# A change to a kernel

A Trainium2 kernel in raw Bass for eight cores. Each change is traced through the code before it is run; then its result is given, and at the end why.

## The inputs

From the reference program:

~~~python
kernel_name = 'mk_decoder_preln_d2_seqx_r8_25a1ff'
~~~

The reference program's inputs, by name, type and shape, before any split over the cores:

~~~text
x: float32 [16, 256, 128]
ctx_1024: float32 [16, 64, 128]
itok_BxSx64_0_2047: int32 [16, 256, 64]
mask_Bx1xSxS2_fk1: float32 [16, 1, 256, 64]
L0_attn_Wkv: float32 [128, 2048]
L0_attn_bkv: float32 [2048]
L0_attn_Wq: float32 [128, 1024]
L0_attn_bq: float32 [1024]
L0_attn_Wp: float32 [1024, 128]
L0_attn_bp: float32 [128]
L0_xattn_W_q: float32 [128, 128]
L0_xattn_W_kv_down: float32 [128, 128]
L0_xattn_W_kv_up: float32 [256, 128]
L0_xattn_W_out: float32 [128, 128]
L0_ffn_ln_scale: float32 [128]
L0_ffn_ln_bias: float32 [128]
L0_ffn_gate_w: float32 [8, 128]
L0_ffn_Wg: float32 [8, 128, 256]
L0_ffn_Wu: float32 [8, 128, 256]
L0_ffn_Wd: float32 [8, 256, 128]
L0_ffn_sWg: float32 [128, 256]
L0_ffn_sWu: float32 [128, 256]
L0_ffn_sWd: float32 [256, 128]
L1_attn_f_in_w: float32 [644, 128]
L1_attn_f_conv_w: float32 [384, 4]
L1_attn_f_conv_b: float32 [384]
L1_attn_f_dt_bias: float32 [4]
L1_attn_f_A_log: float32 [4]
L1_attn_f_Dp: float32 [4]
L1_attn_f_norm_w: float32 [256]
L1_attn_f_out_w: float32 [128, 256]
L1_attn_b_in_w: float32 [644, 128]
L1_attn_b_conv_w: float32 [384, 4]
L1_attn_b_conv_b: float32 [384]
L1_attn_b_dt_bias: float32 [4]
L1_attn_b_A_log: float32 [4]
L1_attn_b_Dp: float32 [4]
L1_attn_b_norm_w: float32 [256]
L1_attn_b_out_w: float32 [128, 256]
L1_xattn_W_q: float32 [128, 1024]
L1_xattn_W_k: float32 [128, 1024]
L1_xattn_W_v: float32 [128, 1024]
L1_xattn_W_o: float32 [1024, 128]
L1_ffn_gate_w: float32 [128, 8]
L1_ffn_gate_b: float32 [8]
L1_ffn_expert_w: float32 [8, 128, 128]
L1_ffn_expert_b: float32 [8, 128]
~~~

## The kernel

This version passes the check below. Parts that the changes do not touch are left out, as marked.

~~~python
from contextlib import ExitStack
import concourse.bass as bass
from concourse import mybir
F32 = mybir.dt.float32
F32R = mybir.dt.float32r
I32 = mybir.dt.int32
BF16 = mybir.dt.bfloat16
ALU = mybir.AluOpType
ACT = mybir.ActivationFunctionType
AX = mybir.AxisListType.X
LN_EXP = "natural_log_exp_and_others"
NCORES = 8
P = 128
BALL, S, D = 16, 256, 128
B = BALL // NCORES
U = S // P
# ... lines 17 to 20 left out
class Scope:
    def __init__(self, nc, stack, prefix, sems):
        self.nc, self.stack, self.prefix, self.sems = nc, stack, prefix, sems
    def sb(self, name, shape, dt=F32):
        return self.stack.enter_context(self.nc.sbuf_tensor(f"{self.prefix}_{name}", shape, dt))
    def ps(self, name, shape, dt=F32):
        return self.stack.enter_context(self.nc.psum_tensor(f"{self.prefix}_{name}", shape, dt))
    def sem(self, name):
        self.sems.append(self.nc.alloc_semaphore(f"{self.prefix}_{name}"))
        return self.sems[-1]
def bcast(ap, n, where):
    return ap.unsqueeze(where).to_broadcast(list(ap.shape[:where]) + [n] + list(ap.shape[where:]))
# ... lines 33 to 36 left out
def keep_busy(pe, out, operand, n):
    for _ in range(n):
        pe.matmul(out, operand, operand, start=True, stop=True)
class NormSems:
    def __init__(self, m):
        self.counted, self.inverted, self.eps_ready = m.sem("counted"), m.sem("inverted"), m.sem("eps_ready")
# ... lines 43 to 46 left out
class Norm:
# ... lines 48 to 57 left out
    def count(self, dve, x, t):
        dve.bn_stats(self.stats[:, t, :], x).then_inc(self.sems.counted, 1)
    def finish(self, dve):
        dve.wait_ge(self.sems.counted, self.base + self.n)
        for t in range(self.n):
            dve.bn_aggr(self.mv[:, t, :], self.stats[:, t, :]).then_inc(self.sems.counted, 1)
    def invert(self, act):
        if self.nth == 1:
            act.wait_ge(self.sems.eps_ready, 1)
        act.wait_ge(self.sems.counted, self.base + 2 * self.n)
        act.activation(self.ln[:, :], self.mv[:, :, 1], ACT.Ln, bias=self.sems.eps[:, 0:1]).then_inc(self.sems.inverted, 1)
        act.wait_ge(self.sems.inverted, 2 * self.nth - 1)
        act.activation(self.rstd[:, :], self.ln[:, :], ACT.Exp, scale=-0.5).then_inc(self.sems.inverted, 1)
# ... lines 71 to 74 left out
class Weights:
# ... lines 76 to 85 left out
    def wait(self, eng, group):
        eng.wait_ge(self.loaded[group], 16 * len(self.groups[group]))
# ... lines 88 to 103 left out
def row_counter(b, m, w, bias):
# ... lines 105 to 109 left out
    step, counted, logged = m.sem("index_step"), m.sem("rows_counted"), m.sem("logged")
    named = count[:, :, :, :].rearrange("p t g r -> p t (g r)")[:, :, 0:K]
    def count_rows(dve):
        w.wait(dve, "idx")
# ... lines 114 to 127 left out
        dve.scalar_tensor_tensor(idx[:, :], groups[:, :], -float(PACK), idx[:, :], ALU.mult, ALU.add).then_inc(step, 1)
        dve.wait_ge(step, 8)
        dve.tensor_scalar(wrap[:, :], idx[:, :], 1.0, float(2**BITS - 1), ALU.is_equal, ALU.mult).then_inc(step, 1)
        dve.tensor_scalar(idx[:, :], idx[:, :], 2.0, float(4**BITS - 1), ALU.is_equal, ALU.mult).then_inc(step, 1)
        dve.wait_ge(step, 10)
# ... lines 133 to 139 stand in the diff
        for g in range(BATCH):
            dve.scalar_tensor_tensor(hits[:, g, :, :].rearrange("p t k -> p (t k)"), groups[:, :], float(BATCH * n + g), unit[:, :],
                                     ALU.is_equal, ALU.mult).then_inc(step, 1)
    def sum_groups(dve, n):
        dve.wait_ge(step, 11 + (BATCH + 1) * n + BATCH)
        dve.tensor_reduce(packed[:, BATCH * n : BATCH * n + BATCH, :], hits[:, :, :, :], AX, ALU.add).then_inc(step, 1)
    def unpack(dve):
# ... lines 147 to 156 left out
        dve.tensor_scalar(log, named, 1.0, None, ALU.max).then_inc(counted, 1)
        dve.tensor_scalar(bias[:, :, :], named, 0.0, NEVER, ALU.is_equal, ALU.mult).then_inc(counted, 1)
    def take_logs(act):
        act.wait_ge(counted, 1)
        act.activation(log, log, ACT.Ln).then_inc(logged, 1)
    def finish_bias(dve):
        dve.wait_ge(logged, 1)
        dve.wait_ge(counted, 2)
        dve.tensor_tensor(bias[:, :, :], bias[:, :, :], log, ALU.add).then_inc(counted, 1)
        dve.wait_ge(counted, 3)
    return count_rows, find_groups, sum_groups, unpack, take_logs, finish_bias, counted
class ExpertHalves:
# ... lines 169 to 184 left out
    def scale_gate(self, dve):
        self.w.wait(dve, "ge")
        dve.tensor_copy(self.lnb_rows[:, :], bcast(self.w["ge_bias"][:, 0], P, 1)).then_inc(self.gate_prep, 1)
# ... lines 188 to 198 left out
    def turn(self, pe, ident, bank, u):
        pe.wait_ge(self.xn_ready, B * u + B)
        for b in range(B):
            mm = pe.transpose(bank[:, P * b : P * b + P], self.xn[:, B * u + b, :], ident[:, :])
        mm.then_inc(self.xn_turned, 1)
    def copy_turned(self, act, bank, u):
        some = slice(B * P * u, B * P * u + B * P)
        act.wait_ge(self.xn_turned, u + 1)
        act.activation(self.xT[:, 0, some], bank[:, 0 : B * P], ACT.Copy).then_inc(self.xT_high, 1)
        act.activation(self.xnT[:, some], bank[:, 0 : B * P], ACT.Copy).then_inc(self.xnT_ready, 1)
# ... lines 209 to 213 left out
    def copy_high(self, act, i):
        n, some = self.parts[i]
        act.activation(self.halves[n][:, 0, some, :], self.raw[n][:, some, :], ACT.Copy).then_inc(self.high, 1)
# ... lines 217 to 220 left out
class CrossContext:
    H, HD = 16, 64
    HP = H // 2
    SCALE = 1.0 / HD**0.5
    def __init__(self, keep, w):
        self.w = w
        self.keyed = keep.sb("keyed", [D, B, self.H, K])
        self.valued = keep.sb("valued", [P, B, self.HP, D])
        self.mask_halves = keep.sb("mask_halves", [P, 2, NT, K], F32R)
        self.ident = keep.sb("ident_rounded", [P, P], F32R)
    def begin(self, m, banks):
        self.blocks = {n: m.sb(f"{n}_blocks", [P, B, self.HP, 2, K]) for n in ("key", "value")}
# ... lines 233 to 236 left out
    def scale_mask(self, pool):
        self.w.wait(pool, "xa")
# ... lines 239 to 244 left out
        pool.tensor_copy(self.ident[:, :], self.w["ident"][:, :]).then_inc(self.mask_low, 1)
    def project(self, pe, which):
        if which == "value":
            pe.wait_ge(self.block_ready, 4)
        else:
            self.w.wait(pe, "xa")
        weight = self.w["xa_wk" if which == "key" else "xa_wv"]
        for c in range(self.HP):
# ... lines 253 to 267 left out
        bank = self.banks[j % 2]
# ... lines 269 to 279 left out
    def copy_folded(self, act, j):
        act.wait_ge(self.fold_mm, j + 1)
        bank = self.banks[j % 2]
        if j < 4:
            op = act.activation(self.keyed[:, :, 4 * j : 4 * j + 4, :].rearrange("p b (c e) k -> p c b (e k)", c=2),
                                bank[:, :].rearrange("p (c b k) -> p c b k", c=2, b=B), ACT.Copy, scale=self.SCALE)
        else:
            b, half = (j - 4) // 2, (j - 4) % 2
            op = act.activation(self.valued[:, b, 4 * half : 4 * half + 4, :], bank[:, :].rearrange("p (c d) -> p c d", d=D), ACT.Copy)
        op.then_inc(self.folded, 1)
class SelfBuffers:
    H, HD = 16, 64
    HP, Q = H // 2, B * H
    PP = P // BALL
    NALL = S // PP
    HT = NALL // U
    def __init__(self, nc, sems):
        H, HP, Q, HT, NALL = self.H, self.HP, self.Q, self.HT, self.NALL
        with ExitStack() as stack:
            m = Scope(nc, stack, "sa", sems)
            with ExitStack() as until_folded:
                folded = Scope(nc, until_folded, "sa", sems)
                self.wqT, self.wkT = folded.sb("wqT", [P, HP, D]), folded.sb("wkT", [P, HP, D])
            self.mh = m.sb("m_heads", [D, 4, 4, D])
            with ExitStack() as until_turned:
                self.xn = Scope(nc, until_turned, "sa", sems).sb("xn", [P, NT, D])
            self.yT = m.sb("yT", [D, U, B, P])
            self.qbias = m.sb("q_bias", [D, H])
            self.one = m.sb("one", [1, P])
            self.idle = m.sb("idle_operand", [P, P])
            self.ccol = m.sb("const_column", [D, 1])
# ... lines 311 to 315 left out
            self.xallT = m.sb("x_all_T", [D, NALL, P])
            self.shifted = m.sb("shifted", [P, 2 * HT, BALL])
            self.rowmax = m.sb("rowmax", [P, 2 * HT])
            self.rowsum = m.sb("rowsum", [P, 2 * HT])
            self.rinv = m.sb("rinv", [P, 2 * HT])
# ... lines 321 to 328 stand in the diff
    def __init__(self, keep):
        self.keys = keep.sb("keys", [P, B, self.H, K])
        self.vals = keep.sb("vals", [P, B, self.HP, self.VW])
        self.cT = keep.sb("cT", [P, B, 2, K])
        self.kT = keep.sb("kT", [P, B, K])
def attentions(nc, block, stack, x, ident, w, sems, own_norm, all_norm, ga_norms, next_norms, bias, sa, gathered, halves, cross):
    H, HD, HP, Q, PP, NALL, HT = sa.H, sa.HD, sa.HP, sa.Q, sa.PP, sa.NALL, sa.HT
    NCH = len(all_norm)
# ... lines 337 to 339 left out
    m = Scope(nc, stack, "sa", sems)
    xall, xallT, xnT, ah, mh, qk, yT = sa.xall, sa.xallT, sa.xnT, sa.ah, sa.mh, sa.qk, sa.yT
    wqT, wkT, one, idle, ccol, qbias = sa.wqT, sa.wkT, sa.one, sa.idle, sa.ccol, sa.qbias
    spread, probsT, shifted, probs = sa.spread, sa.probsT, sa.shifted, sa.probs
    rowmax, rowsum, rinv = sa.rowmax, sa.rowsum, sa.rinv
    oT = qk[:, :, :, :, :].rearrange("d s b h e -> d (s b h e)").rearrange("d (b h s) -> d b h s", b=B, h=H)
    count_rows, find_groups, sum_groups, unpack_counts, take_logs, finish_bias, counted = row_counter(sa.counter, m, w, bias)
    IN = HT // 2
    banks = m.ps("banks", [P, 8, 512])
    psum_bank = [banks[:, n, :] for n in range(8)]
    own_ready, own_turned, own_high, own_low = (m.sem(n) for n in ("own_ready", "own_turned", "own_high", "own_low"))
    a_mm, a_high, a_low, qbias_mm, qbias_ready = (m.sem(n) for n in ("a_mm", "a_high", "a_low", "qbias_mm", "qbias_ready"))
    ccol_mm, ccol_ready, q_mm, q_ready, m_mm, m_ready = (m.sem(n) for n in ("ccol_mm", "ccol_ready", "q_mm", "q_ready", "m_mm", "m_ready"))
    xn_ready, xn_pool, xn_turned, xallT_ready, zeroed = (m.sem(n) for n in ("xn_ready", "xn_pool", "xn_turned", "xallT_ready", "zeroed"))
# ... lines 354 to 360 stand in the diff
    o_banks = [[(0, 1, 2, 3), (6, 7, 4, 0)], [(2, 3, 4, 5), (6, 7, 0, 2)]]
    y_bank, turned_bank = [1, 3], [6, 1]
    Q_BANKS = ((4, 5, 0, 1), (0, 1, 2))
    M_BANKS = (3, 0, 1, 2)
    CCOL_BANK = CTX_BANK = 5
    VAL_BANK = 3
    def q_bank(u, n):
        return psum_bank[Q_BANKS[u][n % len(Q_BANKS[u])]]
    def m_bank(n):
        return psum_bank[M_BANKS[n]]
    def place(h):
        return 2 * (h // 2 // 4) + h % 2, h // 2 % 4
    heads = sorted(range(H), key=place)
    def o_view(u, half, k):
        at = P * u + PP * IN * half
        return oT[:, :, :, at : at + PP * IN].rearrange("d b h (i k e) -> d k (b h) i e", k=PP // 2, e=2)[:, k, :, :, :]
    def o_bank(u, half, k):
        return psum_bank[o_banks[u][half][k]].rearrange("d (i e q) -> d q i e", e=2, q=Q)
    OWN_TILES = 5
    def normalise(eng, n, tiles, ready):
        for g in tiles:
            tile = xall[:, CT * n + g, :]
            all_norm[n].tile(eng, tile, tile, g).then_inc(ready, 1)
    GH, GD, GP, VW = gathered.H, gathered.HD, gathered.HP, gathered.VW
# ... lines 385 to 399 left out
    ps_m, ps_o = psum_bank[2], psum_bank[6]
    ps_ctx = psum_bank[CTX_BANK][:, 0 : B * K].rearrange("p (b k) -> p b k", b=B)
    ps_k = psum_bank[CTX_BANK][:, 128 : 128 + B * K].rearrange("p (b k) -> p b k", b=B)
    ps_v = psum_bank[VAL_BANK][:, 0 : B * D].rearrange("p (b d) -> p b d", b=B)
    halves.begin(g)
    cross.begin(g, [psum_bank[3], psum_bank[7]])
    ctx_mm, ctx_ready, key_mm, key_ready = (g.sem(n) for n in ("ctx_mm", "ctx_ready", "key_mm", "key_ready"))
# ... lines 407 to 414 left out
    def _(sp):
        w.start(sp, "own")
        w.start(sp, "sa_bq")
        for n in range(2):
            half = slice(HP // 2 * n, HP // 2 * n + HP // 2)
# ... lines 420 to 423 left out
        for name in ("sa_vp", "idx", "ga"):
            w.start(sp, name)
        sp.wait_ge(attended, 2)
        for name in ("ge", "xa", "gd", "ss", "te"):
            w.start(sp, name)
    @block.gpsimd
    def _(pool):
# ... lines 431 to 451 stand in the diff
        for b in range(B):
            pool.tensor_tensor(keys[:, b, :, :], bcast(kT[:, b, :], GH, 1), bcast(hmask[:, :], K, 2), ALU.mult).then_inc(keys_ready, 1)
        cross.scale_mask(pool)
    @block.tensor
    def _(pe):
        pe.wait_ge(idle_ready, 1)
        keep_busy(pe, psum_bank[7][:, 0:P], idle[:, :], 14)
        w.wait(pe, "own")
        pe.wait_ge(own_ready, NT)
        for t in range(NT):
            mm = pe.transpose(psum_bank[5][:, P * t : P * t + P], sa.xn[:, t, :], ident[:, :])
        mm.then_inc(own_turned, 1)
        keep_busy(pe, psum_bank[7][:, 0:P], idle[:, :], 4)
        w.wait(pe, "sa_bq")
        bq = w["sa_bq"]
        def fold_queries(half):
            pe.wait_ge(qk_loaded[half], 32)
            for i in range(4):
                for n in (2 * half, 2 * half + 1):
# ... lines 471 to 473 left out
                    mm = pe.matmul(psum_bank[bank][:, P * at : P * at + P], wqT[r : r + HD, c, :], wkT[r : r + HD, c, :], start=True, stop=True)
            mm.then_inc(a_mm, 2)
        def query_bias(some):
            for c in some:
                mm = pe.matmul(psum_bank[6][:, 2 * c : 2 * c + 2], wkT[:, c, :], bq[:, c, :], start=True, stop=True)
# ... lines 479 to 481 left out
        def turn(j):
# ... lines 483 to 486 left out
            if j >= 2:
                pe.wait_ge(xallT_ready, j - 1)
            else:
                pe.wait_ge(qbias_ready, 1)
            for i in range(4):
                mm = pe.transpose(psum_bank[x_bank[j % 2]][:, P * i : P * i + P], xall[:, 4 * j + i, :], ident[:, :])
            mm.then_inc(xn_turned, 1)
        def queries(u, some):
            for n in some:
                at_bank, at = place(heads[n])
                back = len(Q_BANKS[u])
                pe.wait_ge(a_low, at_bank + 1 if u == 0 else 4)
                if u == 0 and n in (2, 3):
                    pe.wait_ge(a_low, n - 1)
                elif n >= back:
                    pe.wait_ge(q_ready, H * u + n - back + 1)
                elif u:
                    pe.wait_ge(q_ready, H)
                product(pe, q_bank(u, n)[:, 0 : B * P], lambda half: ah[:, half, at_bank, at, :],
                        lambda half: xnT[:, half, B * P * u : B * P * u + B * P]).then_inc(q_mm, 1)
        wvT, wp, bv, bp = w["sa_wvT"], w["sa_wp"], w["sa_bv"], w["sa_bp"]
        def fold_values(pair):
            w.wait(pe, "sa_vp")
            pe.wait_ge(a_low, 4)
            pe.wait_ge(q_ready, U * H)
            for i in range(4):
                for n in (2 * pair, 2 * pair + 1):
                    h = heads[4 * n + i]
                    r, c = HD * (h % 2), h // 2
                    at_bank, at = place(h)
# ... lines 517 to 525 stand in the diff
                    for e in range(2):
                        s2, i_all = PP // 2 * (HT * u + i) + k, HT * u + i
                        mm = pe.matmul(psum_bank[s_bank[u]][Q * k : Q * k + Q, BALL * (2 * i + e) : BALL * (2 * i + e) + BALL],
                                       qk[:, s2, :, :, e].rearrange("d b h -> d (b h)"),
                                       xallT[:, i_all, BALL * (2 * k + e) : BALL * (2 * k + e) + BALL],
                                       start=True, stop=True, skip_group_check=True)
            return mm
        pe.wait_ge(own_low, 1)
        for n in range(4):
# ... lines 535 to 545 stand in the diff
        pe.wait_ge(q_ready, H)
        pe.wait_ge(xallT_ready, 4)
        queries(1, [3, 4])
        scores(0, [0, 1, 2])
        queries(1, [5, 6])
        scores(0, [3, 4])
        queries(1, [7, 8])
        scores(0, [5, 6])
        turn(4)
        turn(5)
        queries(1, [9, 10])
        scores(0, [7, 8, 9])
        queries(1, [11, 12])
        scores(0, [10, 11])
        queries(1, [13, 14])
# ... lines 561 to 572 stand in the diff
                if i == 0 and half == 0:
                    pe.wait_ge(probsT_ready, u + 1)
                    if u:
                        pe.wait_ge(o_copied, 7)
                        pe.wait_ge(key_ready, 1)
                        pe.wait_ge(val_ready, 1)
                    else:
                        pe.wait_ge(m_ready, 4)
                if i == 0 and half == 1:
                    pe.wait_ge(o_copied, 8 * u + 1)
                for k in range(4):
                    rows, i_u = slice(2 * BALL * k, 2 * BALL * k + 2 * BALL), IN * half + i
                    mm = pe.matmul(psum_bank[o_banks[u][half][k]][:, 2 * Q * i : 2 * Q * i + 2 * Q], xall[rows, HT * u + i_u, :],
                                   probsT[rows, u, i_u, :], start=True, stop=True)
            if i == IN - 1:
                mm.then_inc(attended, 1)
        def project(u, some):
            pe.wait_ge(o_copied, 2 * 4 * (u + 1))
            y = psum_bank[y_bank[u]][:, 0 : B * P]
            for n in some:
                at_bank, at = place(heads[n])
                mm = pe.matmul(y, mh[:, at_bank, at, :], oT[:, :, heads[n], P * u : P * u + P], start=(n == 0), stop=(n == H - 1))
            if n == H - 1:
                mm.then_inc(projected, 1)
        def turn_y(u):
            pe.wait_ge(y_copied, u + 1)
            for b in range(B):
                mm = pe.transpose(psum_bank[turned_bank[u]][:, D * b : D * b + D], yT[:, u, b, :], ident[:, :])
            mm.then_inc(y_turned, 1)
        def latent():
            w.wait(pe, "ga")
            pe.wait_ge(soft, 8)
            pe.matmul(ps_ctx, w["ga_downT"][:, :], w["ctxT"][:, :], start=True, stop=True).then_inc(ctx_mm, 1)
        def keys_values():
            pe.wait_ge(ctx_ready, 2)
            pe.matmul(ps_k, w["ga_upT"][:, 0:D], cT[:, :, 0, :], start=True, stop=True).then_inc(key_mm, 1)
            for b in range(B):
                mm = pe.matmul(ps_v[:, b, :], cT[:, b, :, :].rearrange("p e k -> p (e k)"), w["ga_upT"][:, D : 2 * D], start=True, stop=True)
            mm.then_inc(val_mm, 1)
        def turn_x(u):
            pe.wait_ge(gxn_ready, B * u + B)
            for b in range(B):
                mm = pe.transpose(ps_m[:, 256 + P * b : 256 + P * b + P], gxn[:, B * u + b, :], ident[:, :])
# ... lines 616 to 621 left out
        def gather_scores(n):
# ... lines 623 to 625 left out
            else:
                pe.wait_ge(o_copied, 4 * 4)
# ... lines 628 to 634 left out
        def turn_probs(n, half):
# ... lines 636 to 641 left out
            for c in range(4 * half, 4 * half + 4):
                mm = pe.transpose(ps_p[:, c, :], gprobs[:, n % 2, P * c : P * c + P], ident[:, :])
# ... lines 644 to 654 left out
        def turn_o(u):
# ... lines 656 to 658 left out
            for b in range(B):
                mm = pe.transpose(ps_m[:, P * b : P * b + P], go[:, b, :], ident[:, :])
            mm.then_inc(o_turned, 1)
        def gather_project(u):
            pe.wait_ge(oT_ready, u + 1)
            for b in range(B):
# ... lines 665 to 676 stand in the diff
                attend(1, 0, range(2 * n - 8, 2 * n - 6))
            if 8 <= n < 12:
                attend(1, 1, range(2 * n - 16, 2 * n - 14))
        for n in range(H):
            project(1, [n])
# ... lines 682 to 721 left out
        halves.turn(pe, ident, psum_bank[4], 0)
# ... lines 723 to 726 left out
        keep_busy(pe, ps_o[:, 0:P], ident[:, :], 10)
        halves.turn(pe, ident, psum_bank[5], 1)
        keep_busy(pe, ps_o[:, 0:P], ident[:, :], 6)
    @block.scalar
    def _(act):
        act.preload_act_table_set(LN_EXP)
        own_norm.invert(act)
        act.wait_ge(own_turned, 1)
        act.activation(xnT[:, 0, :], psum_bank[5], ACT.Copy).then_inc(own_high, 1)
        def copy_a(n):
            act.wait_ge(a_mm, n // 2 * 2 + 2)
# ... lines 738 to 744 stand in the diff
        def copy_queries(u, some):
            for n in some:
                h = heads[n]
                act.wait_ge(q_mm, H * u + n + 1)
                act.activation(qk[:, S // 4 * u : S // 4 * u + S // 4, :, h, :].rearrange("d s b e -> d b s e"),
                               q_bank(u, n)[:, 0 : B * P].rearrange("d (b s e) -> d b s e", b=B, e=2),
                               ACT.Identity, bias=qbias[:, h : h + 1]).then_inc(q_ready, 1)
        def copy_turned(j):
            act.wait_ge(xn_turned, j + 1)
            act.activation(xallT[:, 4 * j : 4 * j + 4, :], psum_bank[x_bank[j % 2]].rearrange("p (i t) -> p i t", t=P),
                           ACT.Copy).then_inc(xallT_ready, 1)
# ... lines 756 to 784 stand in the diff
            act.wait_ge(attended, 2 * u + half + 1)
            for k in some:
                act.activation(o_view(u, half, k), o_bank(u, half, k), ACT.Copy).then_inc(o_copied, 1)
        def copy_y(u):
            act.wait_ge(projected, u + 1)
            act.activation(yT[:, u, :, :], psum_bank[y_bank[u]][:, 0 : B * P].rearrange("d (b s) -> d b s", b=B),
# ... lines 791 to 798 stand in the diff
                act.activation(cT[:, :, e, :], ps_ctx, ACT.Copy).then_inc(ctx_ready, 1)
        def copy_keys():
            act.wait_ge(key_mm, 1)
            act.activation(kT[:, :, :], ps_k, ACT.Copy).then_inc(key_ready, 1)
        def copy_x(u):
            act.wait_ge(gxn_turned, u + 1)
            act.activation(gxnT[:, B * P * u : B * P * u + B * P], ps_m[:, 256:512], ACT.Copy).then_inc(gxnT_ready, 1)
        def copy_gather_queries(u):
            act.wait_ge(gq_mm, u + 1)
            act.activation(qT[:, u, :], ps_m[:, 0 : B * P], ACT.Copy, scale=GSCALE).then_inc(qT_ready, 1)
# ... lines 809 to 813 left out
        def copy_probs(n, half):
            if n >= 2:
                act.wait_ge(gattended, n - 1)
            act.wait_ge(probs_turned, 2 * n + half + 1)
            act.activation(gprobsT[:, n % 2, 4 * half : 4 * half + 4, :], ps_p[:, 4 * half : 4 * half + 4, :], ACT.Copy).then_inc(gprobsT_ready, 1)
        def copy_gathered(u):
            act.wait_ge(o_turned, u + 1)
            act.activation(goT[:, :, :], ps_m[:, 0:256].rearrange("p (b q) -> p b q", b=B), ACT.Copy).then_inc(oT_ready, 1)
        soften(1)
        copy_o(0, 0)
        copy_latent()
# ... lines 825 to 832 stand in the diff
            halves.copy_high(act, i)
        copy_o(1, 1)
        act.wait_ge(ccol_ready, 1)
        copy_y(0)
        ga_norms[0].invert(act)
# ... lines 838 to 843 left out
        ga_norms[1].invert(act)
# ... lines 845 to 866 left out
        next_norms[0].invert(act)
        cross.copy_folded(act, 4)
        cross.copy_folded(act, 5)
        halves.copy_turned(act, psum_bank[4], 0)
# ... lines 871 to 873 left out
        next_norms[1].invert(act)
        halves.copy_turned(act, psum_bank[5], 1)
    @block.vector
    def _(dve):
        w.wait(dve, "own")
# ... lines 879 to 882 left out
        for t in range(NT):
            own_norm.tile(dve, sa.xn[:, t, :], x[:, t, :], t).then_inc(own_ready, 1)
        def statistics(n):
            dve.wait_ge(all_loaded[n], 16)
            for i in range(CT):
                all_norm[n].count(dve, xall[:, CT * n + i, :], i)
            all_norm[n].finish(dve)
        def apply(n):
            all_norm[n].ready(dve)
            normalise(dve, n, range(OWN_TILES), xn_ready)
        def split_a(n):
            dve.wait_ge(a_high, n + 1)
            dve.tensor_tensor(ah[:, 1, n, :, :], psum_bank[n].rearrange("p (c d) -> p c d", d=D), ah[:, 0, n, :, :],
                              ALU.subtract).then_inc(a_low, 1)
        dve.wait_ge(own_high, 1)
        dve.tensor_tensor(xnT[:, 1, :], psum_bank[5], xnT[:, 0, :], ALU.subtract).then_inc(own_low, 1)
# ... lines 899 to 910 left out
        def softmax(u):
            dve.wait_ge(scored, u + 1)
            logits = psum_bank[s_bank[u]].rearrange("p (g t) -> p g t", t=BALL)
            if u:
                dve.wait_ge(soft, 6 * u)
            dve.tensor_reduce(rowmax[:, :], logits, AX, ALU.max).then_inc(soft, 1)
            dve.wait_ge(soft, 6 * u + 1)
            dve.tensor_tensor(shifted[:, :, :], logits, bcast(rowmax[:, :], BALL, 2), ALU.subtract).then_inc(soft, 1)
            dve.wait_ge(exp_ready, u + 1)
            dve.tensor_reduce(rowsum[:, :], probs[:, :, :], AX, ALU.add).then_inc(soft, 1)
# ... lines 921 to 927 stand in the diff
                pick = lambda ap: ap.rearrange("p (i e) t -> p i e t", e=2)[:, :, e, :]
                dve.tensor_tensor(spread[:, :, e, e, :], pick(probs[:, :, :]),
                                  pick(bcast(rinv[:, :], BALL, 2)), ALU.mult).then_inc(soft, 1)
            dve.wait_ge(soft, 6 * u + 6)
            dve.transpose(probsT[:, u, :, :].rearrange("p i (e q) -> p i e q", e=2),
                          spread[:, :, :, :, :].rearrange("p i e f t -> p i e (f t)")).then_inc(probsT_ready, 1)
        def add(u):
            dve.wait_ge(y_turned, u + 1)
            some = slice(B * u, B * u + B)
            dve.tensor_tensor(x[:, some, :], x[:, some, :], psum_bank[turned_bank[u]][:, 0 : B * D].rearrange("p (b d) -> p b d", b=B),
# ... lines 938 to 946 left out
        def take_values():
# ... lines 948 to 950 left out
            dve.tensor_tensor(dst, src, bcast(bcast(pmask[:, :], GD, 2), B * GP, 1), ALU.mult).then_inc(val_ready, 1)
        def shift(n):
# ... lines 953 to 957 left out
            dve.tensor_tensor(glogits[:, :, :], ps_s, bcast(bias[:, n, :], GH, 1), ALU.add).then_inc(logits_ready, 1)
# ... lines 959 to 961 left out
            dve.tensor_tensor(gshifted[:, n % 2, :, :], glogits[:, :, :], bcast(gmax[:, n % 2, :], K, 2),
                              ALU.subtract).then_inc(shifted_ready, 1)
        def divide(n):
# ... lines 965 to 970 left out
            dve.tensor_tensor(go[:, n % B, :].rearrange("p (c e d) -> p c e d", c=GP, e=2), out[:, :, :, 0:GD],
                              bcast(grinv[:, n % 2, :, :], GD, 3), ALU.mult).then_inc(o_ready, 1)
# ... lines 973 to 976 left out
            dve.wait_ge(gx_out, u + 1)
            for b in range(B):
                next_norms[u].count(dve, x[:, B * u + b, :], b)
            next_norms[u].finish(dve)
# ... lines 981 to 989 stand in the diff
        halves.scale_gate(dve)
        for i in range(3):
            halves.subtract(dve, i)
        add(0)
# ... lines 994 to 1013 left out
def gated_experts(nc, block, stack, x, ident, w, sems, norms, next_norms, halves, rows, done):
# ... lines 1015 to 1040 left out
    def _(pe):
# ... lines 1042 to 1050 left out
        def down(e):
            if e == 0:
                w.wait(pe, "gd")
# ... lines 1054 to 1077 left out
        keep_busy(pe, ps_l[:, 0:P], ident[:, :], 14)
        for u in range(U):
            rows.turn(pe, ident, ps_u[0][u], range(B * u, B * u + B))
            keep_busy(pe, ps_l[:, 0:P], ident[:, :], 2)
    @block.scalar
    def _(act):
# ... lines 1084 to 1096 left out
        for u in range(U):
            next_norms[u].invert(act)
# ... lines 1099 to 1101 left out
    def _(dve):
# ... lines 1103 to 1109 left out
        dve.tensor_tensor(g(0), ps_l[:, 0 : NT * E].rearrange("p (t e) -> p t e", e=E), bcast(gs[:, 3, :], E, 2), ALU.mult).then_inc(gated, 1)
        dve.wait_ge(gated, 4)
        dve.tensor_tensor(g(1), g(0), bcast(gbias[:, :], NT, 1), ALU.add).then_inc(gated, 1)
# ... lines 1113 to 1115 left out
        dve.tensor_tensor(g(2), g(1), bcast(gs[:, 4, :], E, 2), ALU.subtract).then_inc(gated, 1)
# ... lines 1117 to 1121 left out
        dve.tensor_tensor(g(4), g(3), bcast(gs[:, 6, :], E, 2), ALU.mult).then_inc(gated, 1)
        dve.wait_ge(gated, 10)
        def choose(n, step):
# ... lines 1125 to 1128 left out
            dve.tensor_tensor(even, left, bcast(top, E, 2), ALU.is_equal).then_inc(gated, 1)
            dve.wait_ge(gated, step + 2)
            dve.tensor_tensor(mark, even, bcast(order[:, :], NT, 1), ALU.mult).then_inc(gated, 1)
# ... lines 1132 to 1134 left out
            dve.tensor_tensor(pick, mark, bcast(first, E, 2), ALU.is_equal).then_inc(gated, 1)
# ... lines 1136 to 1139 left out
        def weigh():
# ... lines 1141 to 1150 left out
            dve.tensor_tensor(weight[:, :, :], g(13), bcast(gs[:, 11, :], E, 2), ALU.mult).then_inc(gated, 1)
# ... lines 1152 to 1194 left out
def put_mask(pe, cross, banks, n):
    for half in range(2):
        for part in range(2):
            pe.matmul(banks[half], cross.ident[:, :], bcast(cross.mask_halves[:, part, n, :], 8, 1), start=(part == 0), stop=False)
def state_space(nc, block, stack, x, ident, w, sems, next_norms, rows, cross, ps_scores):
# ... lines 1200 to 1214 left out
    sc = m.sb("scores", [P, DIRS, NT, P])
# ... lines 1216 to 1269 left out
    def _(pool):
        for d in range(DIRS):
            pool.memset(pad[:, d, :, :, hole(d) : hole(d) + TAPS - 1], 0.0).then_inc(padded, 1)
        w.wait(pool, "ss")
        pool.wait_ge(prep, 9)
        def mask_decays(v, q):
# ... lines 1276 to 1278 left out
            pool.tensor_tensor(an[:, q, :, :], bcast(inclusive(d)[:, :], HEADS, 1), bcast(a[:, d, g, :], P, 2), ALU.mult).then_inc(masked_ready, 1)
        def skip(v, q):
# ... lines 1281 to 1285 left out
            pool.tensor_tensor(xd[:, q, :, :], view, bcast(w["ss_dp"][:, d, :], HEADDIM, 2), ALU.mult).then_inc(xd_ready, 1)
# ... lines 1287 to 1295 left out
    def _(pe):
        w.wait(pe, "ss")
# ... lines 1298 to 1319 left out
        def turn_features(d, g):
# ... lines 1321 to 1323 left out
            for c in range(CH):
                mm = pe.transpose(ps_turned[d][g % 2][:, P * c : P * c + P], xs[:, d, c, g // U, P * (g % U) : P * (g % U) + P], ident[:, :])
# ... lines 1326 to 1369 left out
        def turn(v, q):
# ... lines 1371 to 1374 left out
            for c in range(2):
                mm = pe.transpose(ps_t[q][:, P * c : P * c + P], y3[:, q, P * c : P * c + P], ident[:, :])
# ... lines 1377 to 1426 left out
        rows.turn(pe, ident, turned_rows[0], [B * q for q in range(U)])
# ... lines 1428 to 1432 left out
        rows.turn(pe, ident, turned_rows[1], [B * q + 1 for q in range(U)])
        keep_busy(pe, ps_t[0][:, 384:512], ident[:, :], 4)
    @block.scalar
    def _(act):
        w.wait(act, "ss")
# ... lines 1438 to 1444 left out
        def copy_projections(d):
            for c in range(CH):
                act.wait_ge(in_mm, CH * d + c + 1)
                act.activation(pad[:, d, c, :, first(d) : first(d) + S], ps_in[c][:, :].rearrange("p (b s) -> p b s", b=B), ACT.Copy).then_inc(in_ready, 1)
# ... lines 1449 to 1456 left out
        def copy_c(d):
            act.wait_ge(c_mm, d + 1)
            act.activation(cs[:, d, :], ps_c[:, :], ACT.Copy).then_inc(c_ready, 1)
        def copy_turned(d, g):
            act.wait_ge(turned_in, NT * d + g + 1)
            act.activation(xb[:, d, g, :], ps_turned[d][g % 2][:, 0 : INNER + STATE], ACT.Copy).then_inc(xb_ready, 1)
# ... lines 1463 to 1468 left out
        copy_turned(0, 0)
        copy_turned(0, 1)
        features(1, 1)
        copy_turned(0, 2)
        copy_turned(0, 3)
# ... lines 1474 to 1484 left out
        def copy_state(v):
# ... lines 1486 to 1488 left out
            act.activation(st[:, :], ps_s[0:STATE, 0:INNER], ACT.Copy).then_inc(state_ready, 1)
# ... lines 1490 to 1493 left out
        def copy_gated(v, q):
# ... lines 1495 to 1498 left out
            act.activation(yT[:, q, :, :], ps_t[q][:, 0:INNER].rearrange("p (c j) -> p c j", c=2), ACT.Copy).then_inc(yT_ready, 1)
# ... lines 1500 to 1504 left out
        def invert_rows(b):
            next_norms[b].invert(act)
        def copy_rows(b):
            rows.copy(act, turned_rows[b], rows.xnT[:, :].rearrange("d (u b q) -> d b u q", b=B, u=U)[:, b, :, :])
        def copy_out(v, q):
            d, g = tile(v, q)
            act.wait_ge(out_mm, 2 * v + q + 1)
            act.activation(y_out[:, d, g, :], ps_t[q][:, INNER : INNER + D], ACT.Copy).then_inc(out_ready, 1)
        decays(0, 0)
        copy_c(1)
        copy_turned(1, 0)
        copy_turned(1, 1)
        decays(0, 1)
        for v in range(NV - 1):
            copy_state(v)
            if v == 0:
                copy_turned(1, 2)
                copy_turned(1, 3)
# ... lines 1523 to 1550 left out
    def _(dve):
        w.wait(dve, "ss")
# ... lines 1553 to 1562 left out
        def mask_scores(d):
            dve.wait_ge(g_mm, d + 1)
            dve.tensor_tensor(sc[:, d, :, :], ps_c[:, :].rearrange("p (g i) -> p g i", g=NT), bcast(inclusive(d)[:, :], NT, 1), ALU.mult).then_inc(g_ready, 1)
# ... lines 1566 to 1569 left out
        over_tiles = lambda ap: bcast(ap, NT, 2)
# ... lines 1571 to 1577 left out
        for d in range(DIRS):
            op = dve.tensor_tensor(ow[:, d, :, :], w[f"{dirs[d]}_out_w"][:, :, :], bcast(w[f"{dirs[d]}_norm_w"][:, :], D, 2), ALU.mult)
# ... lines 1580 to 1588 left out
        def times_dt(v, q):
# ... lines 1590 to 1595 left out
            dve.tensor_tensor(ux[:, q, :, :], view, bcast(dt[:, d, g, :], HEADDIM, 2), ALU.mult).then_inc(u_ready, 1)
        def inputs(v, q):
            d, g = tile(v, q)
            n = 2 * v + q
            if q == 0:
# ... lines 1601 to 1604 left out
                dve.tensor_tensor(ud[:, :, :], ux[:, 0, :, :], bcast(eb[:, 0, :], HEADDIM, 2), ALU.mult).then_inc(ud_ready, 1)
            dve.wait_ge(ex_ready, n + 1)
            dve.tensor_tensor(mt[:, q, :, :], ex[:, q, :, :], bcast(sc[:, d, g, :], HEADS, 1), ALU.mult).then_inc(mt_ready, 1)
        flat = lambda ap: ap.rearrange("p h d -> p (h d)")
        def carried(v):
# ... lines 1610 to 1612 left out
            dve.tensor_tensor(yi[:, :, :], ps_s[:, INNER : 2 * INNER].rearrange("p (h d) -> p h d", h=HEADS),
                              bcast(eb[:, 1, :], HEADDIM, 2), ALU.mult).then_inc(inter_ready, 1)
# ... lines 1615 to 1687 left out
class Rows:
# ... lines 1689 to 1698 left out
    def turn(self, pe, ident, bank, tiles):
        self.n_ready += len(tiles)
        pe.wait_ge(self.ready, self.n_ready)
        for i, t in enumerate(tiles):
            mm = pe.transpose(bank[:, P * i : P * i + P], self.xn[:, t, :], ident[:, :])
        mm.then_inc(self.turned, 1)
    def copy(self, act, bank, columns):
        self.n_turned += 1
        act.wait_ge(self.turned, self.n_turned)
        act.activation(columns, bank[:, 0 : B * P].rearrange("p (i q) -> p i q", q=P), ACT.Copy).then_inc(self.xnT_ready, 1)
class ThresholdExperts:
# ... lines 1710 to 1712 left out
    def __init__(self, m, x, ident, w, norms, small, large):
        E = self.E
        self.x, self.ident, self.w, self.norms = x, ident, w, norms
# ... lines 1716 to 1725 left out
        self.both = m.sb("te_both", [P, NT, D])
# ... lines 1727 to 1742 left out
    def turn(self, pe, g):
        pe.wait_ge(self.xn_ready, self.G * g + self.G)
        for i, t in enumerate(self.tiles(g)):
            mm = pe.transpose(self.ps_t[g][:, P * i : P * i + P], self.xn[:, t, :], self.ident[:, :])
        mm.then_inc(self.xn_turned, 1)
    def gate_logits(self, pe, g):
        self.w.wait(pe, "te")
# ... lines 1750 to 1759 left out
    def turn_weights(self, pe, g):
        pe.wait_ge(self.gated, self.STEPS * (g + 1))
        for i, t in enumerate(self.tiles(g)):
            mm = pe.transpose(self.ps_l[g][0 : self.E, P + P * i : 2 * P + P * i], self.weight[:, t, :], self.ident[:, :])
# ... lines 1764 to 1769 left out
    def invert(self, act, g):
        self.norms[g].invert(act)
    def copy_turned(self, act, g):
        act.wait_ge(self.xn_turned, g + 1)
        act.activation(self.xnT[:, self.some(g), :], self.ps_t[g][:, 0 : self.G * P].rearrange("p (t q) -> p t q", q=P), ACT.Copy).then_inc(self.xnT_ready, 1)
# ... lines 1775 to 1777 left out
    def copy_weights(self, act, g):
        act.wait_ge(self.turned, g + 1)
        act.activation(self.wT[:, self.some(g), :], self.ps_l[g][0 : self.E, P : P + self.G * P].rearrange("p (t q) -> p t q", q=P), ACT.Copy).then_inc(self.wT_ready, 1)
    def copy_biases(self, act, g):
        act.wait_ge(self.bias_mm, g + 1)
        act.activation(self.bias[:, self.some(g), :], self.ps_t[g][:, 256 : 256 + self.G * D].rearrange("p (t d) -> p t d", d=D), ACT.Copy).then_inc(self.bias_ready, 1)
# ... lines 1784 to 1795 left out
    def gate(self, dve, g, k):
# ... lines 1797 to 1799 left out
        if k == 0:
            dve.wait_ge(self.logits_mm, g + 1)
            logits = self.ps_l[g][:, 0 : self.G * E].rearrange("p (g e) -> p g e", e=E)
            op = dve.tensor_tensor(gt(0), logits, bcast(self.w["te_gb"][:, :], self.G, 1), ALU.add)
# ... lines 1804 to 1807 left out
        elif k == 2:
            op = dve.tensor_tensor(gt(1), gt(0), bcast(gs(0), E, 2), ALU.subtract)
# ... lines 1810 to 1854 left out
def cross_attention(nc, block, stack, x, ident, w, sems, next_norms, cross, rows, ps_scores, out_dram, stored):
    H, HP = cross.H, cross.HP
# ... lines 1857 to 1890 left out
    def _(pe):
        def scores(n):
            for half in range(2):
                mm = first_scores(pe, cross, rows, ps_s, n, half)
            mm.then_inc(scored, 1)
# ... lines 1896 to 1903 left out
        def attend(n, half):
            if n >= 2 and half == 0:
                pe.wait_ge(x_out, n - 1)
            pe.wait_ge(probsT_ready, 2 * n + half + 1)
            for c in range(4 * half, 4 * half + 4):
                mm = pe.matmul(ps_y[n % 2][:, 0:D], probsT[:, n % 2, c, :], cross.valued[:, TILE_ORDER[n] % B, c, :], start=(c == 0), stop=(c == HP - 1))
            if half:
                mm.then_inc(attended, 1)
# ... lines 1912 to 1944 left out
    def _(act):
# ... lines 1946 to 1950 left out
        def copy_probs(n):
            if n >= 2:
                act.wait_ge(attended, n - 1)
            for half in range(2):
                act.wait_ge(probs_turned, 2 * n + half + 1)
                act.activation(probsT[:, n % 2, 4 * half : 4 * half + 4, :], ps_a[half], ACT.Copy).then_inc(probsT_ready, 1)
# ... lines 1957 to 1974 left out
    def _(dve):
        def shift(n):
# ... lines 1977 to 1983 left out
            dve.tensor_tensor(shifted[:, i, :, :], ps_s[i][:, :, :], bcast(rowmax[:, i, :], K, 2), ALU.subtract).then_inc(shifted_ready, 1)
        def invert(n):
            i = n % 2
            dve.wait_ge(exp_ready, n + 1)
            if n >= 2:
                dve.wait_ge(rinv_ready, n - 1)
                dve.wait_ge(normed_ready, n - 1)
            dve.tensor_reduce(rowsum[:, i, :], probs[:, i, :, :], AX, ALU.add).then_inc(summed, 1)
            dve.wait_ge(summed, n + 1)
            dve.reciprocal(rinv[:, i, :], rowsum[:, i, :]).then_inc(rinv_ready, 1)
# ... lines 1994 to 2013 left out
        w.wait(dve, "te")
# ... lines 2015 to 2050 left out
def decoder(nc, dram, out_dram):
    sems = []
    with ExitStack() as stack:
        m = Scope(nc, stack, "g", sems)
        w = Weights(m, dram, GROUPS)
        x, ident = w["x"], w["ident"]
# ... lines 2057 to 2059 left out
        all_norm = [Norm(m, f"all{n}", S * BALL // P // 4, norm_sems) for n in range(4)]
# ... lines 2061 to 2067 left out
        def run(stage, *args):
            with ExitStack() as own, nc.Block() as block:
                stage(nc, block, own, x, ident, w, stage_sems, *args)
# ... lines 2071 to 2076 left out
        sa = SelfBuffers(nc, sems)
# ... lines 2078 to 2159 left out
~~~

## The check

Each version is built for the chip and then run in the instruction-level simulator with its race detector on. The run must end, and the outputs must be finite and agree with the reference within bounds. A version can fail by a data race, a semaphore race, a deadlock, NaN or inf, wrong values, a read of memory that it has not written, or a refusal by the build. The simulator fills memory that was never written with NaN and refuses most reads of bytes that still belong to an earlier tile.

## Change 1, to the kernel above

~~~diff
--- before.py
+++ after.py
@@ -133,7 +133,6 @@
         dve.scalar_tensor_tensor(unit[:, :], wrap[:, :], 1.0, idx[:, :], ALU.add, ALU.add).then_inc(step, 1)
         dve.wait_ge(step, 11)
         find_groups(dve, 0)
-        sum_groups(dve, 0)
     def find_groups(dve, n):
         if n:
             dve.wait_ge(step, 11 + BATCH + 1)
@@ -321,8 +320,6 @@
             self.probsT = m.sb("probsT", [P, U, HT, 2 * Q])
             self.xall = m.sb("x_all", [P, NALL, D])
             self.qk = m.sb("queries", [D, S // 2, B, H, 2])
-            self.vsum = m.sb("value_bias_terms", [P, HP, D])
-            self.ones = m.sb("ones", [P, 1])
 class GatheredKeys:
     H, HD = 16, 8
     HP, VW = H // 2, 2 * (HD + 1)
@@ -354,7 +351,6 @@
     scored, soft, exp_ready, probsT_ready = (m.sem(n) for n in ("scored", "soft", "exp_ready", "probsT_ready"))
     attended, o_copied, projected, x_out = (m.sem(n) for n in ("attended", "o_copied", "projected", "x_out"))
     idle_ready, y_copied, y_turned = m.sem("idle_ready"), m.sem("y_copied"), m.sem("y_turned")
-    vsum_ready = m.sem("value_bias_terms_ready")
     qk_loaded = [m.sem(f"qk_loaded{n}") for n in range(2)]
     all_loaded = [m.sem(f"x_all_loaded{n}") for n in range(NCH)]
     s_bank, x_bank = [4, 5], [6, 7]
@@ -431,21 +427,13 @@
         pool.memset(idle[:, :], 0.0).then_inc(idle_ready, 1)
         own_norm.sems.set_eps(pool)
         pool.memset(one[:, :], 1.0).then_inc(zeroed, 1)
-        pool.memset(sa.ones[:, :], 1.0).then_inc(zeroed, 1)
         pool.memset(spread[:, :, :, :, :], 0.0).then_inc(zeroed, 1)
         for n in range(NCH):
             all_norm[n].ready(pool)
             normalise(pool, n, range(OWN_TILES, CT), xn_pool)
-        w.wait(pool, "sa_vp")
-        vsum, wp, bv = sa.vsum, w["sa_wp"], w["sa_bv"]
-        pool.tensor_tensor(vsum[:, :, :], wp[:, :, :], bcast(bv[:, :], D, 2), ALU.mult).then_inc(vsum_ready, 1)
-        for n, c in ((1, 4), (2, 2), (3, 1)):
-            pool.wait_ge(vsum_ready, n)
-            pool.tensor_tensor(vsum[:, 0:c, :], vsum[:, 0:c, :], vsum[:, c : 2 * c, :], ALU.add).then_inc(vsum_ready, 1)
-        pool.wait_ge(vsum_ready, 4)
-        pool.tensor_tensor(vsum[0:1, 0, :], vsum[0:1, 0, :], w["sa_bp"][:, :], ALU.add).then_inc(vsum_ready, 1)
         w.wait(pool, "ga")
         pool.wait_ge(key_ready, 1)
+        pool.wait_ge(counted, 2)
         for h2 in range(2):
             col = vals[:, :, :, h2 * (GD + 1) + GD].rearrange("p b c -> p (b c)")
             pool.tensor_copy(col, bcast(pmask[:, h2], B * GP, 1)).then_inc(ones_ready, 1)
@@ -517,9 +505,11 @@
                     mm = pe.matmul(m_bank(n)[:, P * at : P * at + P], wvT[r : r + HD, c, :], wp[r : r + HD, c, :], start=True, stop=True)
             mm.then_inc(m_mm, 2)
         def fold_bias():
-            pe.wait_ge(vsum_ready, 5)
             pe.wait_ge(soft, 8)
-            pe.matmul(psum_bank[CCOL_BANK][:, 384:385], sa.vsum[:, 0, :], sa.ones[:, :], start=True, stop=True).then_inc(ccol_mm, 1)
+            column = psum_bank[CCOL_BANK][:, 384:385]
+            for c in range(HP):
+                pe.matmul(column, wp[:, c, :], bv[:, c : c + 1], start=(c == 0), stop=False)
+            pe.matmul(column, bp[:, :], one[0:1, 0:1], start=False, stop=True).then_inc(ccol_mm, 1)
         def scores(u, some):
             for i in some:
                 for k in range(4):
@@ -535,11 +525,11 @@
             queries(0, [n])
             mm = query_bias(range(2 * n, 2 * n + 2))
         mm.then_inc(qbias_mm, 1)
-        keep_busy(pe, psum_bank[7][:, 0:P], idle[:, :], 6)
-        queries(0, range(4, 8))
+        keep_busy(pe, psum_bank[7][:, 0:P], idle[:, :], 3)
+        queries(0, range(4, 10))
         turn(0)
         turn(1)
-        queries(0, range(8, H))
+        queries(0, range(10, H))
         turn(2)
         turn(3)
         queries(1, range(3))
@@ -561,12 +551,15 @@
         scores(0, [12, 13])
         queries(1, [15])
         scores(0, [14, 15]).then_inc(scored, 1)
+        pe.wait_ge(q_ready, U * H)
+        pe.wait_ge(xallT_ready, 6)
         turn(6)
         turn(7)
+        scores(1, range(4))
         fold_values(0)
+        scores(1, range(4, 8))
+        fold_values(1)
         pe.wait_ge(xallT_ready, NTURN)
-        scores(1, range(8))
-        fold_values(1)
         scores(1, range(8, HT)).then_inc(scored, 1)
         def attend(u, half, some):
             for i in some:
@@ -665,12 +658,10 @@
                 mm = pe.matmul(ps_m[:, 256 + P * b : 256 + P * b + P], goT[:, b, :], w["ga_outT"][:, :], start=True, stop=True)
             mm.then_inc(gprojected, 1)
         attend(0, 0, range(IN))
-        fold_bias()
         latent()
         attend(0, 1, range(IN))
         keys_values()
-        pe.wait_ge(o_copied, 2)
-        keep_busy(pe, psum_bank[y_bank[0]][:, 0:P], ident[:, :], 3)
+        fold_bias()
         for n in range(H):
             project(0, [n])
             if 4 <= n < 8:
@@ -738,7 +729,6 @@
             act.activation(ah[:, 0, n, :, :], psum_bank[n].rearrange("p (c d) -> p c d", d=D), ACT.Copy).then_inc(a_high, 1)
         for n in range(4):
             copy_a(n)
-        all_norm[0].invert(act)
         act.wait_ge(qbias_mm, 1)
         act.activation(qbias[:, :], psum_bank[6][:, 0:H], ACT.Copy).then_inc(qbias_ready, 1)
         act.wait_ge(qbias_ready, 1)
@@ -756,29 +746,29 @@
         def soften(u):
             act.wait_ge(soft, 6 * u + 2)
             act.activation(probs[:, :, :], shifted[:, :, :], ACT.Exp, scale=SCALE).then_inc(exp_ready, 1)
-        copy_queries(0, range(6))
-        all_norm[1].invert(act)
-        copy_queries(0, range(6, 8))
+        copy_queries(0, range(1))
+        all_norm[0].invert(act)
+        copy_queries(0, range(1, 10))
         copy_turned(0)
         copy_turned(1)
-        copy_queries(0, range(8, 10))
+        all_norm[1].invert(act)
+        copy_queries(0, range(10, 14))
         all_norm[2].invert(act)
-        copy_queries(0, range(10, 15))
-        all_norm[3].invert(act)
-        copy_queries(0, range(15, H))
+        copy_queries(0, range(14, H))
         copy_turned(2)
         copy_turned(3)
-        copy_queries(1, range(3))
-        copy_queries(1, range(3, 9))
+        copy_queries(1, range(1))
+        all_norm[3].invert(act)
+        copy_queries(1, range(1, 9))
         copy_turned(4)
         copy_turned(5)
         copy_queries(1, range(9, H))
-        copy_turned(6)
-        copy_turned(7)
         def copy_values(n):
             act.wait_ge(m_mm, n // 2 * 2 + 2)
             act.activation(mh[:, n, :, :], m_bank(n).rearrange("p (c d) -> p c d", d=D), ACT.Copy).then_inc(m_ready, 1)
         soften(0)
+        copy_turned(6)
+        copy_turned(7)
         for n in range(4):
             copy_values(n)
         def copy_o(u, half, some=range(4)):
@@ -791,8 +781,6 @@
                            ACT.Identity, bias=ccol[:, 0:1]).then_inc(y_copied, 1)
         def copy_latent():
             act.wait_ge(ctx_mm, 1)
-            act.wait_ge(ccol_mm, 1)
-            act.activation(ccol[:, :], psum_bank[CCOL_BANK][:, 384:385], ACT.Copy).then_inc(ccol_ready, 1)
             act.wait_ge(exp_ready, U)
             act.wait_ge(soft, 6 * U)
             for e in range(2):
@@ -825,8 +813,10 @@
         copy_o(0, 1, range(2))
         copy_keys()
         copy_o(0, 1, range(2, 4))
+        act.wait_ge(ccol_mm, 1)
+        act.activation(ccol[:, :], psum_bank[CCOL_BANK][:, 384:385], ACT.Copy).then_inc(ccol_ready, 1)
+        copy_o(1, 0)
         take_logs(act)
-        copy_o(1, 0)
         act.wait_ge(counted, 3)
         w.wait(act, "ge")
         for i in range(3):
@@ -921,7 +911,7 @@
             dve.wait_ge(soft, 6 * u + 3)
             dve.reciprocal(rinv[:, :], rowsum[:, :]).then_inc(soft, 1)
             dve.wait_ge(soft, 6 * u + 4)
-            dve.wait_ge(zeroed, 3)
+            dve.wait_ge(zeroed, 2)
             if u:
                 dve.wait_ge(probsT_ready, u)
             for e in range(2):
@@ -981,9 +971,10 @@
         count_rows(dve)
         softmax(0)
         softmax(1)
-        find_groups(dve, 1)
+        sum_groups(dve, 0)
         w.wait(dve, "ga")
         take_values()
+        find_groups(dve, 1)
         sum_groups(dve, 1)
         unpack_counts(dve)
         finish_bias(dve)
~~~

### Trace

1. Hunks in order.
 - `count_rows` loses `sum_groups(dve, 0)` (semaphore `step`, buffers `hits`, `packed`).
 - `SelfBuffers` loses `vsum` and `ones`, and `vsum_ready` goes.
 - Pool loses the `ones` memset (one `zeroed` increment) and the `vsum` chain with its `sa_vp` and `vsum_ready` waits. It gains `pool.wait_ge(counted, 2)`.
 - `fold_bias` becomes nine matmuls into bank 5, column 384.
 - PE: `keep_busy` 6 to 3, and queries split at 10.
 - PE: new waits before `turn(6)`, and `scores(1, ...)` interleaved with `fold_values`.
 - PE: `fold_bias()` moves from before `latent()` to after `keys_values()`, and the `o_copied` 2 wait with its `keep_busy` goes.
 - ACT: inverts, `copy_turned(6)` and `copy_turned(7)` move. The `ccol` copy moves from `copy_latent` to after `copy_o(0, 1, range(2, 4))`. `take_logs` follows `copy_o(1, 0)`.
 - DVE: `zeroed` 3 becomes 2. `sum_groups(0)` follows the softmaxes, and `find_groups(1)` follows `take_values`.

2. `step` counts. `find_groups(0)` adds BATCH on top of 11. `sum_groups(0)` waits for `11 + BATCH` and adds one. `find_groups(1)` waits for `11 + BATCH + 1`, and `sum_groups(1)` for `11 + 2*BATCH + 1`. In the new DVE order each value is produced before it is waited for, and `hits` is summed before it is rewritten. The counts hold.

3. `zeroed`: the printed increments are `one` and `spread`, so 2 is the total of what remains. Does PE read `one` before its memset is known to be complete? `fold_bias` waits `soft` 8. DVE waits `zeroed` 2 in softmax(0) before the increments that give `soft` 5 and 6, so `soft` 8 implies that `one` is written.

4. Operands of the new `fold_bias`. `wp[:, c, :]` is [128, 128] and `bv[:, c : c + 1]` is [128, 1], for c = 0..7; `bp[:, :]` with `one[0:1, 0:1]` contracts over one row. The sum matches the old `vsum` reduction: sum over p and c of wp times bv, plus bp. One start, eight matmuls without it, and no other group of bank 5 in between. PE already waited `sa_vp` in `fold_values`. Values and shapes are right.

5. Queries and turns. For u = 0, `back` is 4. n = 4 waits `q_ready` 1, n = 9 waits 6, n = 10 waits 7 and n = 15 waits 12. ACT copies queries 0..9 before `copy_turned(0)`, as PE needs. `invert(0)` now follows the first query copy, which needs `qbias_ready`, and so queries 0..3 and `a_low` 2. Could DVE sit in `apply(0)` before `split_a(1)`? The DVE order is in left-out lines, so no cycle can be claimed. The invert order 0, 1, 2, 3 is kept, so the shared `inverted` counts hold. `turn(0)` and `turn(1)` need chunk 0. `invert(1)` follows their copies and precedes the need of `turn(2)`.

6. Early scores. P = 128 and BALL = 16 give PP = 8, NALL = 32, HT = 16. `scores(1, range(8))` reads `xallT` tiles 16..23, filled by `copy_turned(4)` and `copy_turned(5)`, and `xallT_ready` 6 covers them. `q_ready` 32 covers `qk` and the last readers of the query banks. Tiles 24..31 wait for `NTURN`. ACT does `soften(0)` before `copy_turned(6)`. It needs `soft` 2 from softmax(0), which needs `scored` 1, already issued by PE. There is no cycle here.

7. Pool's `counted` 2 comes from `unpack_counts` on DVE, preceded by `take_values` and `sum_groups(1)`. The printed part of that path waits for nothing that Pool makes later. `take_logs` now stands behind `copy_o(1, 0)`, which needs `attended` 3. That needs `val_ready`, given by `take_values` before DVE's `finish_bias`. No printed cycle.

8. Bank 5, first meeting. `keys_values` writes `ps_k` (bank 5, from column 128) and increments `key_mm`. ACT's `copy_keys` then reads bank 5. PE goes on to `fold_bias()`, whose only wait is `pe.wait_ge(soft, 8)`, passed already in `latent`. Does anything hold the nine matmuls until `key_ready`? The first wait on `key_ready` is in `attend(1, 0)`, later. So PE writes to bank 5 are unordered with an ACT read of bank 5 on the same partitions. The Trainium skill's page on PSUM says that a different address in the same bank and quadrant still collides and must be guarded by semaphore. ACT does two `copy_o` pieces first, so the actual overlap depends on timing, but no line excludes it. Before the change, `fold_bias` preceded the ctx matmul, and ACT read both after `ctx_mm` and `ccol_mm`. `keys_values` then waited for `ctx_ready` 2.

9. Bank 5, second meeting. ACT order is `copy_o(0, 1, range(2, 4))`, which brings `o_copied` to 8, then `wait_ge(ccol_mm, 1)`, then the read of `psum_bank[5][:, 384:385]`. PE's `project(0, [n])` waits for `o_copied` 8. At n = 4 `attend(1, 0, range(0, 2))` begins, with waits `probsT_ready` 2, `o_copied` 7, `key_ready` 1 and `val_ready` 1. Every ACT signal among them is given before the `ccol` copy. `o_banks[1][0]` is (2, 3, 4, 5), so k = 3 writes bank 5. With Q = 32, trip i writes columns 64i..64i+63. i = 0 writes 0..63, and i = 6 at n = 7 writes 384..447.

10. Does any wait order the `ccol` read before that write? `ccol_ready` is waited for by ACT itself before `copy_y(0)`. No PE wait on it stands between `project(0, [0])` and n = 7, and that loop is printed whole. `turn_y(0)` would imply it through `y_copied`, but PE cannot have passed that for u = 0, since `projected` comes only after n = 15. The same bytes, column 384 of bank 5, are thus read by ACT and overwritten by PE with nothing between. Five projections before the first `attend` make the read likely to finish first in time, but that is no order.

11. The removed `o_copied` 2 wait guarded the `keep_busy` into bank 1, which is gone as well. `project(0)` waits for 8, so bank 1 stays guarded.

12. Ranking. Deadlock, values and unwritten reads find no support in the printed lines. Two unordered pairs of a PE write and an ACT read stand in bank 5: `fold_bias` against `copy_keys` (same bank), and `attend(1, 0)` against the moved `ccol` copy (same bytes). The first is met earlier; the second is independent of how bank conflicts are judged. The forecast is a data race reported by the race detector.

Verdict before the run: it fails with a data race (chance of passing: 10 in 100).

### Result

The version failed with a data race.

~~~text
PsumBankConflict: PSUM bank conflict (core 0): Activation READ(sa_banks) and the earlier PE WRITE(sa_banks) both use PSUM bank 5, partitions 0-31, and nothing orders them: the earlier instruction is PE instruction #525 and engine Activation is only synchronized with PE instructions through #515.
Prior Instruction I-780 :  PE Matmult out=[dt.float32@sa_banks_set+2944:[[4096, 128], [1, 1]]] in=[dt.float32@g_w_sa_bv_set+7:[[8, 128], [1, 1]], dt.float32@g_w_sa_wp_set+896:[[1024, 128], [1, 128]]] start_tensor_calc=False stop_tensor_calc=False tile_size=(128, 128) tile_position=(0, 0) 
Current Instruction I-1263 : ACT Activation wait:S[ga_key_mm]>=1 out=[dt.float32@ga_kT_set:[[128, 128], [1, 128]]] in=[dt.float32@sa_banks_set+2688:[[4096, 128], [1, 128]], 0, 1, 0] func=ActivationFunctionType.Copy  update:S[ga_key_ready]++1
~~~

## Trying a fix

Step 8 found it: offset 2944 is bank 5, column 384 (`fold_bias`, c = 7), and 2688 is column 128 (`copy_keys`). `fold_bias` needs a `key_ready` wait. The same slip in steps 9 and 10 needs a `ccol_ready` wait in `attend(1, 0)`.

~~~diff
--- before.py
+++ after.py
@@ -507,4 +507,5 @@
         def fold_bias():
             pe.wait_ge(soft, 8)
+            pe.wait_ge(key_ready, 1)
             column = psum_bank[CCOL_BANK][:, 384:385]
             for c in range(HP):
@@ -568,4 +569,5 @@
                     if u:
                         pe.wait_ge(o_copied, 7)
+                        pe.wait_ge(ccol_ready, 1)
                         pe.wait_ge(key_ready, 1)
                         pe.wait_ge(val_ready, 1)
~~~

PE now starts the bias matmuls after `copy_keys`, and writes bank 5 in `attend(1, 0)` after the `ccol` copy. Neither wait closes a cycle: ACT reaches `copy_keys` from `attended` 2, issued before `fold_bias`, and the `ccol` copy from `ccol_mm`, issued before the projections. No count changes. The remaining risk is a fault hidden behind the first, most likely in the left-out buffer layout around `take_values` and the moved group counting. Chance of passing: 82 in 100.

The patched version passed the check.

The run confirms that the two waits together satisfy the check; neither was tested alone, and the patched version was not run on a chip. The patch cures the fault. It gives up the overlap of `fold_bias` with `copy_keys`. The `ccol_ready` wait also holds k = 0..2 of `attend(1, 0)`, in banks 2 to 4; it could stand just before the first k = 3 matmul, and `key_ready` there is now redundant.

## Why change 1 failed

The deciding rule is in the message and on the Trainium skill's PSUM page: accesses by two engines must be ordered by bank and quadrant, and different columns do not help. Before the change, `ctx_ready` 2 came after the `ccol` copy, so the PE writes to bank 5 from `keys_values` on followed it.

A chip is exposed too: by that page an actual overlap raises `PSUM_COLLISION` and mostly gives the reader wrong data.

The trace in hindsight. The forecast was right. Step 8 decided it, and its account of `fold_bias` against `copy_keys` holds.

Step 5 left the DVE order open because it rests on left-out lines. The patched version keeps that part and passed, so no deadlock arises there in the simulator.

The second fault, in steps 9 and 10, was not reached by the failing run. It follows from the printed lines, and the patched version closes it with the `ccol_ready` wait.

To carry over. When a matmul group is moved behind another group in the same PSUM bank, check that every other engine's read or write in the same bank and quadrant is ordered before or after the moved matmuls, even at disjoint columns. Check as well that the next PE writes there are ordered after the read of the moved group's result.
